# A change to a kernel

A Trainium2 kernel in raw Bass. Each change is traced through the code before it is run; then its result is given, and at the end why.

## The inputs

From the reference program:

~~~python
kernel_name = 'mk_xattn_ffn_d2_seqx_r8_f35d84'
~~~

The reference program's inputs, by name, type and shape:

~~~text
x: float32 [32, 128, 128]
ctx_1024: float32 [32, 77, 128]
L0_xattn_Wq: float32 [128, 128]
L0_xattn_bq: float32 [128]
L0_xattn_Wk: float32 [128, 128]
L0_xattn_bk: float32 [128]
L0_xattn_Wv: float32 [128, 128]
L0_xattn_bv: float32 [128]
L0_xattn_Wo: float32 [128, 128]
L0_xattn_bo: float32 [128]
L0_ffn_Wg: float32 [128, 16]
L0_ffn_w1: float32 [16, 128, 512]
L0_ffn_w2: float32 [16, 512, 128]
L1_ffn_W_up: float32 [512, 128]
L1_ffn_W_down: float32 [128, 512]
L1_ffn_W_q: float32 [512, 128]
L1_ffn_keys: float32 [4, 64, 2, 64]
L1_ffn_down_embed: float32 [512, 128]
L1_ffn_up_embed: float32 [512, 128]
~~~

## The kernel

This version passes the check below. Parts that the changes do not touch are left out, as marked.

~~~python
from contextlib import ExitStack
import numpy as np
import concourse.bass as bass
from concourse import mybir
F32 = mybir.dt.float32
BF16 = mybir.dt.bfloat16
U32 = mybir.dt.uint32
ALU = mybir.AluOpType
ACT = mybir.ActivationFunctionType
AXX = mybir.AxisListType.X
P = 128
D = 128
NT = 32
# ... lines 14 to 19 left out
DH = D // HEADS_A
KJ = TK // HEADS_A
KA = KJ * HEADS_A
NE = 16
CAP = NT * P // NE
F = 512
FC = F // P
NBUF = 4
HP = 4
NK = 64
TOP = 8
PE_N = 512
XI = PE_N // NK
LATE = 4
SUMS = TOP + (TOP - 1) * LATE
DENSE = XI * NK
WIDE = DENSE + SUMS
# ... lines 37 to 42 stand in the diff
class Steps:
    def __init__(self, eng, sem):
        self.eng, self.sem, self.n = eng, sem, 0
    def turn(self):
        self.eng.sem_clear(self.sem)
        self.n = 0
    def mark(self, ins):
        ins.then_inc(self.sem, 1)
        self.n += 1
        return self.n
    def need(self, n):
        self.eng.wait_ge(self.sem, n)
    def __call__(self, ins):
        self.need(self.mark(ins))
def program(nc, a):
    with ExitStack() as ctx:
        def sb(name, shape, dt=F32):
# ... lines 60 to 62 left out
        banks = ctx.enter_context(nc.psum_tensor("banks", [P, 8 * 512], F32))
        bank = [banks[:, n * 512:(n + 1) * 512] for n in range(8)]
        two = range(2)
# ... lines 66 to 70 left out
        before = sb("before", [P, P], BF16)
# ... lines 72 to 81 left out
        pp = [arena[:, 2 + p, 0:HP * WIDE].rearrange("p (h w) -> p h w", h=HP) for p in two]
# ... lines 83 to 100 left out
        w_down_t = sb("w_down_t", [P, FC, D])
        down_t = sb("down_t", [P, PE_N])
# ... lines 103 to 105 left out
        z1 = sb("z1", [P, 2 * HP * NK])
# ... lines 107 to 149 left out
        first = [sb(f"first{p}", [P, HP, 3 * TOP]) for p in two]
        sim_y = [sb(f"sim_y{p}", [P, HP - 1, NK]) for p in two]
        picked_all = sb("picked", [P, 2, HP * WIDE])
        picked = [picked_all[:, p, :].rearrange("p (h w) -> p h w", h=HP) for p in two]
        made_x = picked_all[:, :, :].rearrange("p o w -> p (o w)")[:, 0:NT * D].rearrange("p (n d) -> p n d", n=NT)
        xt = [sb(f"xt{p}", [P, P]) for p in two]
        h1 = [sb(f"h1{p}", [P, FC, P]) for p in two]
# ... lines 157 to 185 left out
        (down_mm, xt3_mm, xt3_ready, cxh_ready, sim_mm, sim_ready, score_mm, up_mm, h1_ready, near_ready, vv_ready,
         best_ready, own_ready, bexp_ready, norm_ready, pp_ready, picked_ready, weighed, silu_ready, tail_ready, wt_mm,
         out_mm, x4_ready) = map(sem, (
            "down_mm xt3_mm xt3_ready cxh_ready sim_mm sim_ready score_mm up_mm h1_ready near_ready vv_ready "
            "best_ready own_ready bexp_ready norm_ready pp_ready picked_ready weighed silu_ready tail_ready wt_mm "
            "out_mm x4_ready").split())
        xt_in = [sem(f"xt_in{p}") for p in two]
        wt_ready = [sem(f"wt_ready{p}") for p in two]
# ... lines 194 to 197 left out
        def results(p):
            return bank[4 * p + 3][:, P:P + D]
        def top_y(p):
            return sims(p)[:, 0][:, :, 0:TOP]
        def most(p):
# ... lines 203 to 207 left out
        FIRST = 0
# ... lines 209 to 221 left out
        def _(sp):
            begin(sp, (*x_in, *xe_in, *y_out, *xt_in), 16)
            def load_blocks(i):
                for p in two:
                    sp.wait_ge(x_in[p], 16 + 32 * i)
                    sp.dma_start(x_all[:, bass.ds(i * TT + p * BT, BT), :],
                                 x_rows[:, bass.ds(i * TT + p * BT, BT), :]).then_inc(x_in[p], 16)
                    sp.dma_start(ctx_t[:, bass.ds(i * TT + p * BT, BT), :],
# ... lines 230 to 232 left out
            sp.dma_start(wq1[:, :, :], a["w_q"].rearrange("(c q) d -> q c d", q=P)).then_inc(wts_z, 16)
            sp.dma_start(keys1[:, :, :], a["keys"]).then_inc(wts_z, 16)
            for b in range(NBUF):
                load_expert(sp, b, b)
            sp.dma_start(ctx_nat[:, :, :], a["ctx"].rearrange("b k d -> k b d")).then_inc(ctx_in, 16)
            for t, src in ((w_up_t[:, :], a["w_up_t"]), (w_down_t[:, :, :], a["w_down_t"].rearrange("(c i) d -> i c d", c=FC)),
                           (down_t[:, :], a["down_t"]), (up_e[:, :, :], a["up_e"].rearrange("(c i) d -> i c d", c=FC))):
                sp.dma_start(t, src).then_inc(wts_d, 16)
            with sp.Fori(2, NI) as i:
                load_blocks(i)
            for n in two:
                for p in two:
                    sp.wait_ge(scattered[n][p], 16 * BT * (NI // 2))
            def load_slots(i, b):
                sp.wait_ge(xe_in[b], 16 + 16 * i)
                sp.dma_start(xe[b][:, :, :],
                             a["slots"][bass.ds(i * NBUF * CAP + b * CAP, CAP), :].rearrange("(s p) d -> p s d", p=P)
                             ).then_inc(xe_in[b], 16)
            def experts(i, more):
                for b in range(NBUF):
                    if more:
                        sp.wait_ge(xet_mm, 1 + NBUF * i + b + 1)
                        load_slots(i + 1, b)
                    sp.wait_ge(y_ready, 1 + NBUF * i + b + 1)
                    sp.dma_start(a["made"][bass.ds(i * NBUF * CAP + b * CAP, CAP), :].rearrange("(s p) d -> p s d", p=P),
                                 ye[b % 2][:, :, :]).then_inc(y_out[b % 2], 16)
                    if more:
                        load_expert(sp, i * NBUF + NBUF + b, b)
            for b in range(NBUF):
                load_slots(0, b)
            with sp.Fori(0, NE // NBUF - 1) as i:
                experts(i, True)
# ... lines 265 to 271 stand in the diff
            def store_d(i):
                for p in two:
                    sp.wait_ge(x4_ready, 1 + 2 * i + p + 1)
# ... lines 275 to 281 stand in the diff
                load_d(i)
                store_d(i - 2)
            store_d(NT // 2 - 2)
            store_d(NT // 2 - 1)
            for p in two:
                sp.wait_ge(stored[p], 16 * (NT // 2))
        @block.gpsimd
        def _(pool):
            step = Steps(pool, pool_steps)
            step(pool.memset(ident[:, :], 0.0))
            step(pool.affine_select(out=ident[:, :], in_=ident[:, :], compare_op=ALU.not_equal, fill=1.0, base=0,
                                    pattern=[[-1, P]], channel_multiplier=1))
            hm = head_mask[:, :].rearrange("p (j h) -> p j h", j=KJ)
            step(pool.memset(head_mask[:, :], 1.0))
            step(pool.affine_select(out=hm, in_=hm, compare_op=ALU.is_ge, fill=0.0, base=0,
                                    pattern=[[0, KJ], [-DH, HEADS_A]], channel_multiplier=1))
            step(pool.affine_select(out=hm, in_=hm, compare_op=ALU.is_ge, fill=0.0, base=DH - 1,
# ... lines 299 to 315 left out
            def roots1(i):
# ... lines 317 to 321 left out
                step(pool.tensor_tensor(nb[:, :], mv[:, :, 0], rstd[:, :], ALU.mult))
                pool.tensor_scalar(nb[:, :], nb[:, :], -1.0, None, ALU.mult).then_inc(rstd1_ready, 1)
            def roots2(i):
# ... lines 325 to 329 left out
                step(pool.tensor_tensor(nb2[:, :], mv2[:, :, 0], rstd2[:, :], ALU.mult))
                pool.tensor_scalar(nb2[:, :], nb2[:, :], -1.0, None, ALU.mult).then_inc(rstd2_ready, 1)
# ... lines 332 to 338 left out
            def rows(i):
                tiles = slice(i * TT, i * TT + TT)
# ... lines 341 to 343 left out
                step(pool.tensor_scalar(row_f[:, :], e_less[:, :], float(CAP), float(NE * CAP), ALU.mult, ALU.add))
                step(pool.tensor_tensor(gather_row[:, tiles], row_f[:, :], loc[:, :], ALU.add))
                step(pool.tensor_tensor(row_f[:, :], gather_row[:, tiles], dump_row[:, tiles], ALU.subtract))
                step(pool.tensor_tensor(row_f[:, :], row_f[:, :], valid[:, :], ALU.mult))
# ... lines 348 to 381 left out
            def biases3(g):
# ... lines 383 to 386 left out
                step(pool.tensor_tensor(cnb[p][:, :], cmv3[p][:, :, 0], crstd[p][:, :], ALU.mult))
                pool.tensor_scalar(cnb[p][:, :], cnb[p][:, :], -1.0, None, ALU.mult).then_inc(crstd3_ready, 1)
            for p in two:
                pool.wait_ge(y_out[p], 16 + 16 * (NE // 2))
            hold(pool, made_row_ready, 1)
            gathers(0)
            gathers(1)
            gathers(2)
            gathers(3)
            for g in range(NB):
                biases3(g)
                if g + 4 < NB:
                    gathers(g + 4)
            def sums(i, p):
                pool.wait_ge(near_ready, 2 * i + p + 1)
                pool.tensor_tensor(vv[p][:, 0:HP - 1, 0:DENSE].rearrange("p h (i j) -> p h i j", i=XI),
# ... lines 403 to 419 stand in the diff
            for h in LAST_HEADS:
                pool.tensor_tensor(pp[1][:, h, :], pp[1][:, h, :], picked[1][:, h, :], ALU.mult).then_inc(weighed, 1)
        @block.scalar
        def _(act):
            begin(act, (*wt_ready, xet_ready, h1_ready))
            for t, name in ((wk_t, "wk_t"), (wv_t, "wv_t")):
                act.dma_start(t[:, :], a[name]).then_inc(wts_kv, 16)
            for t, src in ((bk[:, :], a["bk"].rearrange("(e o) -> e o", o=1)), (bv[:, :], a["bv"].rearrange("(e o) -> e o", o=1))):
                act.dma_start(t, src).then_inc(wts_kv, 16)
            for t, src in ((wq[:, :], a["wq"]), (wo_t[:, :], a["wo_t"]), (bq[:, :], a["bq"].rearrange("(e o) -> e o", o=1)),
                           (wg[:, :], a["wg"]),
                           (bo_rows[:, :], a["bo"].rearrange("(o e) -> o e", o=1).broadcast_to([KA, D]))):
                act.dma_start(t, src).then_inc(wts_a, 16)
            def copy(done, dst, src):
                act.activation(dst, src, ACT.Copy).then_inc(done, 1)
            def normalise(first, dst, scale, bias, done):
                for t in range(BT):
                    ins = act.activation(dst[:, t, :], x_all[:, first + t, :], ACT.Identity,
# ... lines 438 to 454 left out
            def exps(i, p):
                act.wait_ge(shift_ready, 2 * i + p + 1)
                act.activation(attn[p][:, :, :], attn[p][:, :, :], ACT.Exp, scale=DH ** -0.5).then_inc(exp_ready, 1)
# ... lines 458 to 472 left out
            def choice_exps(i):
                act.wait_ge(lshift_ready, i + 1)
                act.activation(lexp[:, :, :], lexp[:, :, :], ACT.Exp).then_inc(lexp_ready, 1)
            def turn(i, j, more):
                exps(i, 0)
                if j is not None:
                    slot_rows(j, 1)
                probabilities_out(i, 0)
                exps(i, 1)
                probabilities_out(i, 1)
                attended_out(i, 0)
                if more:
                    normalised(i + 1, 0)
                    normalised(i + 1, 1)
                attended_out(i, 1)
                if j is not None:
                    choice_exps(j)
                if more:
                    keys_out(i + 1, 0)
                    tokens_out(i + 1, 0)
                    keys_out(i + 1, 1)
                slot_rows(i, 0)
                if more:
                    tokens_out(i + 1, 1)
# ... lines 497 to 502 left out
            for i in range(NI):
                turn(i, i - 1 if i else None, i + 1 < NI)
# ... lines 505 to 509 left out
            with act.Fori(0, NE // NBUF) as i:
# ... lines 511 to 531 left out
            def roots2(g):
# ... lines 533 to 537 left out
                act.activation(cscale[p][:, :], cve2[p][:, :], ACT.Exp, scale=-0.5).then_inc(crstd2_ready, 1)
            def roots3(g):
# ... lines 540 to 544 left out
                act.activation(crstd[p][:, :], cve3[p][:, :], ACT.Exp, scale=-0.5).then_inc(croot3_ready, 1)
            def exps(g):
                p = g % 2
                act.wait_ge(crstd2_ready, g + 1)
                act.wait_ge(cbias_ready, g + 1)
                if g >= 2:
                    act.wait_ge(x3_ready, g - 1)
                for t in range(BT):
                    ins = act.activation(sc[p][:, t, :], sc[p][:, t, :], ACT.Exp, bias=cbias[p][:, t:t + 1],
                                         scale=cscale[p][:, t:t + 1], accum_out=csum[p][:, t:t + 1])
                ins.then_inc(cexp_ready, 1)
# ... lines 556 to 572 left out
            exps(0)
# ... lines 574 to 576 left out
            exps(1)
            tokens_out(2)
            probabilities_out(1)
            for g in range(NB - 2):
                roots3(g)
                roots2(g + 2)
                last_tokens(g)
                exps(g + 2)
                if g + 3 < NB:
                    tokens_out(g + 3)
                last_tokens_out(g)
                probabilities_out(g + 2)
            roots3(NB - 2)
            last_tokens(NB - 2)
            last_tokens_out(NB - 2)
            def similarities(i, p):
                act.wait_ge(sim_mm, 2 * i + p + 1)
                if i is not FIRST:
                    act.wait_ge(vv_ready, 2 * i - 2 + p + 1)
                act.activation(first[p][:, :, TOP:2 * TOP], sims(p)[:, 0, :, NK - XI:NK], ACT.Copy)
# ... lines 597 to 602 stand in the diff
                for p in two:
                    act.wait_ge(best_ready, 1 + 2 * i + p + 1)
                    act.activation(bexp[p][:, :, :], best[p][:, :, :], ACT.Exp).then_inc(bexp_ready, 1)
            def exps(i, p):
                act.wait_ge(best_ready, 1 + 2 * i + p + 1)
                if i is not FIRST:
                    act.wait_ge(wt_mm, 2 * i - 2 + p + 1)
                act.wait_ge(vv_ready, 2 * i + p + 1)
                act.wait_ge(own_ready, 2 * i + p + 1)
# ... lines 612 to 634 stand in the diff
                silus(i, 0)
# ... lines 636 to 655 stand in the diff
        @block.tensor
        def _(pe):
            begin(pe, (xet_mm, h_mm, y_mm, up_mm))
            pe.wait_ge(consts, 1)
            def tile(i, p, t):
                return x_all[:, i * TT + p * BT + t, :]
            def keys_values(i, p):
                blk = slice(i * TT + p * BT, i * TT + p * BT + BT)
                pe.wait_ge(x_in[p], 16 + 32 * i + 32)
                if i:
                    pe.wait_ge(u_ready, 2 * (i - 1) + p + 1)
                kv = bank[p][:, :].rearrange("p (v b k) -> p v b k", v=2, b=BT)
                pe.matmul(kv[:, 0], wk_t[:, :], ctx_t[:, blk, 0:KA], start=True, stop=True)
                pe.matmul(kv[:, 1], wv_t[:, :], ctx_t[:, blk, 0:KA], start=True, stop=True).then_inc(kv_mm, 1)
            def projected_keys(i, p):
                pe.wait_ge(km_ready, 2 * i + p + 1)
                pe.wait_ge(vm_ready, 2 * i + p + 1)
# ... lines 673 to 686 left out
            def scores(i, p):
                pe.wait_ge(xnt_ready, 2 * i + p + 1)
                pe.wait_ge(g_ready, 2 * i + p + 1)
                pe.wait_ge(wg_ready, 1)
                pe.matmul(bank[2 + p][:, 0:BT * KA], bq_rows[:, :], km[p][:, :, :].rearrange("p b k -> p (b k)"),
                          start=True, stop=False)
                for t in range(BT):
                    ins = pe.matmul(bank[2 + p][:, t * KA:(t + 1) * KA], xn_t[p][:, t, :], gk[p][:, t, :],
                                    start=False, stop=t == BT - 1)
                ins.then_inc(sc_mm, 1)
# ... lines 697 to 725 left out
            def places(i):
# ... lines 727 to 729 left out
                for t in range(TT - 1):
                    left = TT - 1 - t
                    pe.matmul(o[:, (t + 1) * NE:].rearrange("p (b e) -> p b e", b=left), ones_bf[:, :],
                              onehot[:, t:t + 1, :].broadcast_to([P, left, NE]), start=False, stop=False)
                if i:
                    pe.wait_ge(carry_ready, i)
                pe.matmul(o.rearrange("p (b e) -> p b e", b=TT), ones_bf[:, :],
                          carry[:, :].unsqueeze(1).broadcast_to([P, TT, NE]), start=False, stop=True).then_inc(loc_mm, 1)
# ... lines 738 to 747 left out
            def turn(i, j, more):
                scores(i, 0)
                if j is not None:
                    places(j)
                values(i, 0)
                scores(i, 1)
                probabilities_t(i, 0)
                values(i, 1)
                attention(i, 0)
                if more:
                    keys_values(i + 1, 0)
                probabilities_t(i, 1)
                attended_t(i, 0)
                if more:
                    keys_values(i + 1, 1)
                attention(i, 1)
                if more:
                    projected_keys(i + 1, 0)
                logits(i, 0)
                attended_t(i, 1)
                if more:
                    projected_keys(i + 1, 1)
                    tokens_t(i + 1, 0)
                logits(i, 1)
                if more:
                    tokens_t(i + 1, 1)
            for i in range(NI):
                turn(i, i - 1 if i else None, i + 1 < NI)
# ... lines 776 to 779 left out
            for s in two:
                for h in range(HP):
                    c, lo = s * 2 + h // 2, (h % 2) * NK
                    ins = pe.matmul(bank[1 + 4 * (h % 2)][:, c * NK:(c + 1) * NK], wq1[lo:lo + NK, c, :],
                                    keys1[lo:lo + NK, c, :], start=True, stop=True, skip_group_check=True)
# ... lines 785 to 791 left out
            with pe.Fori(0, NE // NBUF) as i:
# ... lines 793 to 798 left out
                def hidden(b):
                    pe.wait_ge(w_in[b], 32 * i + 32)
                    pe.wait_ge(xet_ready, 1 + NBUF * i + b + 1)
                    for c in range(FC):
                        ins = pe.matmul(bank[2 + 2 * (b % 2) + c // 2][:, (c % 2) * CAP:(c % 2 + 1) * CAP],
                                        w1[b][:, c * P:(c + 1) * P], xe_t[b % 2][:, :], start=True, stop=True)
                    ins.then_inc(h_mm, 1)
# ... lines 806 to 816 left out
                hidden(0)
                hidden(1)
                for b in range(2, NBUF):
                    slots_t(b)
                    make(b - 2)
                    hidden(b)
# ... lines 823 to 835 left out
            def scores(g):
                p = g % 2
                pe.wait_ge(cxnt_ready, g + 1)
                if g >= 2:
                    pe.wait_ge(cmax_ready, g - 1)
                for t in range(BT):
                    ins = pe.matmul(bank[4 * p + 1][:, t * TK:(t + 1) * TK], xn_t[p][:, t, :], ctx_t[:, g * BT + t, :],
                                    start=True, stop=True)
                ins.then_inc(csc_mm, 1)
# ... lines 845 to 866 left out
                    ins = pe.transpose(bank[4 * p + 3][:, t * P:(t + 1) * P], xh[p][:, t, :], ident[:, :])
                ins.then_inc(xt3_mm, 1)
            tokens_t(0)
            scores(0)
            tokens_t(1)
            probabilities_t(0)
            scores(1)
            for g in range(NB - 1):
                attention(g)
                if g:
                    last_tokens_t(g - 1)
                if g + 2 < NB:
                    tokens_t(g + 2)
                probabilities_t(g + 1)
                if g + 2 < NB:
                    scores(g + 2)
# ... lines 883 to 905 stand in the diff
                    pe.wait_ge(x4_ready, 1 + 2 * i - 2 + p + 1)
# ... lines 907 to 913 stand in the diff
                    pe.wait_ge(h1_ready, 1 + 2 * j + 2 + p + 1)
                for c in range(FC):
                    for h in range(HP):
                        n = P - 1 if c == FC - 1 and h > 0 else P
                        ins = pe.matmul(bank[4 * p][0:n, c * P:(c + 1) * P], pp[p][:, h, c * P:c * P + n], ident[:, :],
                                        is_transpose=True, start=h == 0, stop=h == HP - 1)
                ins.then_inc(wt_mm, 1)
            def add_experts(j, p, more=True):
                pe.wait_ge(wt_ready[p], 1 + j + 1)
                if more:
                    pe.wait_ge(picked_ready, 1 + 2 * j + 2 + p + 1)
# ... lines 925 to 959 stand in the diff
                for c in range(FC):
                    if h == 0 and c == FC - 1:
                        pe.wait_ge(tail_ready, NT)
                    rows = P - 1 if c == FC - 1 and h > 0 else P
                    ins = pe.matmul(bank[4][0:rows, c * P:(c + 1) * P], pp[1][:, h, c * P:c * P + rows], ident[:, :],
                                    is_transpose=True, start=False, stop=n == HP - 1, skip_group_check=True)
            ins.then_inc(wt_mm, 1)
            for p in two:
                add_experts(NT // 2 - 1, p, more=False)
        @block.vector
        def _(dve):
            begin(dve, (y_ready, x4_ready, best_ready, picked_ready))
            step = Steps(dve, dve_steps)
            def own_tile(i, p, t):
                return x_all[:, i * TT + p * BT + t, :]
            def own_statistics(i, p, bn, mv, done):
# ... lines 976 to 986 left out
            def keys_values(i, p):
# ... lines 988 to 992 left out
                for v, (dst, bias, done) in enumerate(((km, bk, km_ready), (vm, bv, vm_ready))):
                    dve.scalar_tensor_tensor(out=dst[p][:, :, :], in0=kv[:, v], scalar=bias[:, 0:1],
                                             in1=head_mask[:, :].unsqueeze(1).broadcast_to([P, BT, KA]),
                                             op0=ALU.add, op1=ALU.mult).then_inc(done, 1)
            def values(i, p):
# ... lines 998 to 1000 left out
                dve.scalar_tensor_tensor(out=uv[p][:, :, :], in0=bo_rows[:, :].unsqueeze(1).broadcast_to([KA, BT, D]),
                                         scalar=1.0 / HEADS_A,
                                         in1=bank[p][0:KA, :].rearrange("p (b d) -> p b d", b=BT),
                                         op0=ALU.mult, op1=ALU.add).then_inc(u_ready, 1)
            def shift(i, p):
# ... lines 1006 to 1011 left out
                dve.tensor_tensor(attn[p][:, :, :].rearrange("p b (j h) -> p b j h", j=KJ), s,
                                  m.unsqueeze(2).broadcast_to([P, BT, KJ, HEADS_A]), ALU.subtract).then_inc(shift_ready, 1)
            def divide(i, p):
# ... lines 1015 to 1019 left out
                dve.tensor_tensor(s, s, m.unsqueeze(2).broadcast_to([P, BT, KJ, HEADS_A]), ALU.mult).then_inc(attn_ready, 1)
# ... lines 1021 to 1029 left out
            def choices(i):
                lg = bank[7][:, 0:TT * NE].rearrange("p (b e) -> p b e", b=TT)
                numbers = expert_less[:, :].unsqueeze(1).broadcast_to([P, TT, NE])
# ... lines 1033 to 1037 left out
                step(dve.tensor_tensor(logit[:, :, :], lg, lmax[:, :].unsqueeze(2).broadcast_to([P, TT, NE]), ALU.subtract))
                step(dve.scalar_tensor_tensor(out=place[:, :, :], in0=logit[:, :, :], scalar=0.0, in1=numbers,
                                              op0=ALU.is_ge, op1=ALU.mult))
                step(dve.tensor_reduce(e_less[:, :], place[:, :, :], AXX, ALU.min))
                dve.tensor_tensor(onehot[:, :, :], numbers, e_less[:, :].unsqueeze(2).broadcast_to([P, TT, NE]),
                                  ALU.is_equal).then_inc(oh_ready, 1)
            def choice_shift(i):
# ... lines 1045 to 1047 left out
                dve.tensor_tensor(lexp[:, :, :], logit[:, :, :], rstd2[:, :].unsqueeze(2).broadcast_to([P, TT, NE]),
                                  ALU.mult).then_inc(lshift_ready, 1)
            def locations(i):
# ... lines 1051 to 1054 left out
                dve.tensor_tensor(place[:, :, :], onehot[:, :, :],
                                  bank[7][:, 256:256 + TT * NE].rearrange("p (b e) -> p b e", b=TT),
                                  ALU.mult).then_inc(loc_read, 1)
                dve.wait_ge(loc_read, i + 1)
                dve.tensor_reduce(loc[:, :], place[:, :, :], AXX, ALU.add).then_inc(loc_ready, 1)
            def gates(i):
# ... lines 1061 to 1064 left out
                step(dve.tensor_tensor(gate[:, i * TT:i * TT + TT], lsum[:, :], valid[:, :], ALU.mult))
            def turn(i, j, more):
                shift(i, 0)
                if j is not None:
                    locations(j)
                divide(i, 0)
                values(i, 0)
                shift(i, 1)
                if more:
                    statistics1(i + 1, 0)
                divide(i, 1)
                add_attention(i, 0)
                values(i, 1)
                statistics2(i, 0)
                if more:
                    keys_values(i + 1, 0)
                add_attention(i, 1)
                if more:
                    keys_values(i + 1, 1)
                statistics2(i, 1)
                if i + 2 < NI:
                    statistics1(i + 2, 1)
                if j is not None:
                    gates(j)
                choices(i)
                choice_shift(i)
            step.turn()
# ... lines 1092 to 1096 left out
            dve.tensor_copy(bq_rows[:, :], bq[:, :].broadcast_to([P, P])).then_inc(wg_ready, 1)
# ... lines 1098 to 1102 left out
            for i in range(NI):
                turn(i, i - 1 if i else None, i + 1 < NI)
            locations(NI - 1)
            dve.wait_ge(z_mm, 2 * HP)
            for r in two:
                put = z1[:, :].rearrange("p (c r k) -> p c r k", c=HP, r=2)[:, :, r]
# ... lines 1109 to 1113 left out
            with dve.Fori(0, NE // NBUF) as i:
# ... lines 1115 to 1133 left out
            def combine(g):
                dve.wait_ge(gathered[g], 16 * BT)
                for n in range(g * BT, g * BT + BT):
                    ins = dve.scalar_tensor_tensor(out=tile(n), in0=made_x[:, n, :], scalar=gate[:, n:n + 1],
                                                   in1=tile(n), op0=ALU.mult, op1=ALU.add)
# ... lines 1139 to 1157 left out
            def maximum(g):
# ... lines 1159 to 1162 left out
                step(dve.tensor_tensor(sc[p][:, :, :], bank[4 * p + 1][:, 0:BT * TK].rearrange("p (b k) -> p b k", b=BT),
                                       causal[:, :].unsqueeze(1).broadcast_to([P, BT, TK]), ALU.add))
                dve.tensor_reduce(cmax[p][:, :], sc[p][:, :, :], AXX, ALU.max, negate=True).then_inc(cmax_ready, 1)
            def biases(g):
# ... lines 1167 to 1169 left out
                dve.tensor_tensor(cbias[p][:, :], cmax[p][:, :], cscale[p][:, :], ALU.mult).then_inc(cbias_ready, 1)
# ... lines 1171 to 1174 left out
            def add_attention(g):
                p = g % 2
                dve.wait_ge(co_mm, g + 1)
                for t in range(BT):
                    n = g * BT + t
                    ins = dve.scalar_tensor_tensor(out=tile(n), in0=bank[4 * p + 3][:, t * D:(t + 1) * D],
                                                   scalar=csum[p][:, t:t + 1], in1=tile(n), op0=ALU.mult, op1=ALU.add)
                ins.then_inc(x3_ready, 1)
            step.turn()
# ... lines 1184 to 1205 left out
            def near_tops(i, p):
                hold(dve, sim_ready, 2 * i + p + 1)
                for h in range(HP):
                    ins = dve.max(first[p][:, h, 0:TOP], sims(p)[:, 0, h, 0:NK - XI])
                step(ins)
                for h in range(HP):
                    ins = dve.max(top_y(p)[:, h, :], sims(p)[:, 1, h, :])
                for h in range(HP):
                    ins = dve.max(first[p][:, h, 2 * TOP:3 * TOP], first[p][:, h, 0:2 * TOP])
                step(ins)
                step(dve.tensor_tensor(most(p), first[p][:, :, 2 * TOP], top_y(p)[:, :, 0], ALU.add))
                dve.tensor_tensor(near[p][:, :, :], first[p][:, :, :], most(p).unsqueeze(2).broadcast_to([P, HP, 3 * TOP]),
                                  ALU.subtract).then_inc(near_ready, 1)
            def own_sums(i, p):
                dve.wait_ge(near_ready, 2 * i + p + 1)
                dve.tensor_tensor(vv[p][:, HP - 1, 0:DENSE].rearrange("p (i j) -> p i j", i=XI),
                                  near[p][:, HP - 1, TOP:2 * TOP].unsqueeze(2).broadcast_to([P, XI, NK]),
                                  sims(p)[:, 1, HP - 1, :].unsqueeze(1).broadcast_to([P, XI, NK]),
                                  ALU.add).then_inc(own_ready, 1)
            def best_pairs(i, p):
                dve.wait_ge(near_ready, 2 * i + p + 1)
                top = top_y(p)
                dst = vv[p][:, :, DENSE:ROOM].rearrange("p h (s w) -> p h s w", s=2)
                firsts = near[p][:, :, :].rearrange("p h (s k) -> p h s k", s=3)[:, :, 0:3:2]
                dve.tensor_tensor(dst[:, :, :, 0:TOP], firsts[:, :, :, 0:1].broadcast_to([P, HP, 2, TOP]),
                                  top.unsqueeze(2).broadcast_to([P, HP, 2, TOP]), ALU.add)
                for s in two:
                    ins = dve.tensor_tensor(dst[:, :, s, TOP:SUMS].rearrange("p h (r c) -> p h r c", c=LATE),
                                            firsts[:, :, s, 1:TOP].unsqueeze(3).broadcast_to([P, HP, TOP - 1, LATE]),
                                            top[:, :, 0:LATE].unsqueeze(2).broadcast_to([P, HP, TOP - 1, LATE]), ALU.add)
                step(ins)
                for h in range(HP):
                    ins = dve.max(best[p][:, h, :], vv[p][:, h, WIDE:ROOM])
                ins.then_inc(best_ready, 1)
            def pick(i, p):
                dve.wait_ge(best_ready, 1 + 2 * i + p + 1)
                dve.wait_ge(vv_ready, 2 * i + p + 1)
                dve.wait_ge(own_ready, 2 * i + p + 1)
                dve.wait_ge(score_mm, 2 * i + p + 1)
                for h in range(HP):
                    ins = dve.scalar_tensor_tensor(out=picked[p][:, h, :], in0=vv[p][:, h, 0:WIDE],
                                                   scalar=best[p][:, h, TOP - 1:TOP], in1=scores_of(p),
                                                   op0=ALU.is_ge, op1=ALU.mult)
                ins.then_inc(picked_ready, 1)
            def norms(i, p):
                dve.wait_ge(bexp_ready, 2 * i + p + 1)
                step(dve.tensor_reduce(bsum[p][:, :], bexp[p][:, :, :], AXX, ALU.add))
                dve.reciprocal(bsum[p][:, :], bsum[p][:, :]).then_inc(norm_ready, 1)
            def tail(j, p, last=None):
                dve.wait_ge(silu_ready, 2 * j + p + 1 if last is None else NT + HP - 1)
                dve.tensor_reduce(pp[p][:, 0, PE_N - 1:PE_N], pp[p][:, :, PE_N - 1:WIDE], mybir.AxisListType.XY, ALU.add
                                  ).then_inc(tail_ready, 1)
            def result(j, p):
                dve.wait_ge(out_mm, 2 * j + p + 1)
                xs = x_all[:, bass.ds(2 * j + p, 1), :].rearrange("p o d -> p (o d)")
# ... lines 1261 to 1296 stand in the diff
            result(NT // 2 - 1, 1)
def kernel(**inputs):
    from concourse import bacc
    from concourse.bass_utils import run_bass_kernel_spmd
    i = {name: np.asarray(value) for name, value in inputs.items()}
    keys = i["L1_ffn_keys"].transpose(2, 0, 3, 1)
    keys = keys.reshape(2, HP // 2, 2 * NK, NK).reshape(HP, P, NK).transpose(1, 0, 2)
    arrays = {
        "x": i["x"], "ctx": i["ctx_1024"], "ctx_t": i["ctx_1024"].transpose(2, 0, 1),
        "wq": i["L0_xattn_Wq"], "wk_t": i["L0_xattn_Wk"].T, "wv_t": i["L0_xattn_Wv"].T, "wo_t": i["L0_xattn_Wo"].T,
        "bq": i["L0_xattn_bq"], "bk": i["L0_xattn_bk"], "bv": i["L0_xattn_bv"], "bo": i["L0_xattn_bo"],
        "wg": i["L0_ffn_Wg"], "w1": i["L0_ffn_w1"], "w2": i["L0_ffn_w2"],
        "w_up_t": i["L1_ffn_W_up"].T, "w_down_t": i["L1_ffn_W_down"].T, "w_q": i["L1_ffn_W_q"], "keys": keys,
        "down_t": i["L1_ffn_down_embed"].T, "up_e": i["L1_ffn_up_embed"],
    }
    arrays = {name: np.ascontiguousarray(value) for name, value in arrays.items()}
# ... lines 1313 to 1318 left out
    return run_bass_kernel_spmd(nc, [arrays], core_ids=[0]).results[0]["out"]
~~~

## The check

Each version is built for the chip and then run in the instruction-level simulator with its race detector on. The run must end, and the outputs must be finite and agree with the reference within bounds. A version can fail by a data race, a semaphore race, a deadlock, NaN or inf, wrong values, a read of memory that it has not written, or a refusal by the build. The simulator fills memory that was never written with NaN and refuses most reads of bytes that still belong to an earlier tile. The race detector takes semaphore waits and drains, with what follows from them, as order. Queue order serves between TensorE's matmuls and transposes, except in the row-tile case below; on another engine it does not order a compute instruction's write after an earlier compute instruction's read, whatever the distance. It also counts as data races, when nothing orders them, two engines on one PSUM bank and 32-partition quadrant, reads included; two matmuls from different row tiles of one tiling mode into one bank and quadrant; and two Pool instructions in which different Q7 cores both read or both write the same 16 partitions, the cores being counted from each operand's start partition. A wait on an engine's compute instruction covers its earlier compute instructions. Most reads of SBUF or PSUM bytes last written under another tensor's name are refused, padding included.

## Change 1, to the kernel above

~~~diff
--- before.py
+++ after.py
@@ -37,6 +37,7 @@
 ROOM = WIDE + SUMS
 HD = 1
 LAST_HEADS = (1, 2, 3, 0)
+HALVES = (slice(0, HP // 2), slice(HP // 2, HP))
 EPS = 1e-5
 MASKED = -1e30
 DUMP = NT * P
@@ -265,7 +266,8 @@
             experts(NE // NBUF - 1, False)
             def load_d(i):
                 for p in two:
-                    sp.wait_ge(up_mm, 1 + 2 * i)
+                    if i is not FIRST:
+                        sp.wait_ge(score_mm, 2 * i - 2 + p + 1)
                     sp.wait_ge(xt_in[p], 16 + 16 * i)
                     sp.dma_start(xt[p][:, :], x3_t[:, bass.ds(i * 2 + p, 1), :].rearrange("d o t -> d (o t)")
                                  ).then_inc(xt_in[p], 16)
@@ -275,7 +277,7 @@
                     sp.dma_start(out_rows[:, bass.ds(i * 2 + p, 1), :],
                                  x_all[:, bass.ds(i * 2 + p, 1), :]).then_inc(stored[p], 16)
             sp.wait_ge(xt3_ready, 1)
-            load_d(0)
+            load_d(FIRST)
             load_d(1)
             sp.wait_ge(xt3_ready, NB)
             with sp.Fori(2, NT // 2) as i:
@@ -403,17 +405,18 @@
                                    near[p][:, 0:HP - 1, TOP:2 * TOP].unsqueeze(3).broadcast_to([P, HP - 1, XI, NK]),
                                    sim_y[p][:, :, :].unsqueeze(2).broadcast_to([P, HP - 1, XI, NK]),
                                    ALU.add).then_inc(vv_ready, 1)
-            def weigh(i, p):
+            def weigh(i, p, heads=slice(0, HP)):
                 pool.wait_ge(pp_ready, 2 * i + p + 1)
                 pool.wait_ge(picked_ready, 1 + 2 * i + p + 1)
-                pool.tensor_tensor(pp[p][:, :, :], pp[p][:, :, :], picked[p][:, :, :], ALU.mult).then_inc(weighed, 1)
+                pool.tensor_tensor(pp[p][:, heads, :], pp[p][:, heads, :], picked[p][:, heads, :], ALU.mult).then_inc(weighed, 1)
+            sums(0, 0)
+            sums(0, 1)
             with pool.Fori(0, NT // 2 - 1) as i:
-                sums(i, 0)
-                sums(i, 1)
                 weigh(i, 0)
-                weigh(i, 1)
-            sums(NT // 2 - 1, 0)
-            sums(NT // 2 - 1, 1)
+                for heads in HALVES:
+                    weigh(i, 1, heads)
+                sums(i + 1, 0)
+                sums(i + 1, 1)
             weigh(NT // 2 - 1, 0)
             pool.wait_ge(pp_ready, NT)
             pool.wait_ge(picked_ready, 1 + NT)
@@ -597,6 +600,8 @@
                 copy(sim_ready, sim_y[p][:, :, :], sims(p)[:, 1, 0:HP - 1])
             def hidden(i, p):
                 act.wait_ge(up_mm, 1 + 2 * i + p + 1)
+                if i is not FIRST:
+                    act.wait_ge(down_mm, 2 * i - 2 + p + 1)
                 act.activation(h1[p][:, :, :], bank[4 * p][:, :].rearrange("p (c t) -> p c t", c=FC), ACT.Silu
                                ).then_inc(h1_ready, 1)
             def best_exps(i):
@@ -612,23 +617,21 @@
                 act.activation(pp[p][:, :, :], vv[p][:, :, 0:WIDE], ACT.Exp).then_inc(pp_ready, 1)
             def silus(i, p):
                 act.wait_ge(norm_ready, 2 * i + p + 1)
-                act.wait_ge(weighed, 2 * i + p + 1)
                 for h in range(HP):
+                    if h == 0 or p and h == HP // 2:
+                        act.wait_ge(weighed, 3 * i + p + 1 + (1 if h else 0))
                     ins = act.activation(pp[p][:, h, :], pp[p][:, h, :], ACT.Silu, scale=bsum[p][:, h:h + 1])
                 ins.then_inc(silu_ready, 1)
             def weights_out(i, p):
                 act.wait_ge(wt_mm, 2 * i + p + 1)
                 copy(wt_ready[p], w_t[p][:, :, :], bank[4 * p][:, :].rearrange("p (c t) -> p c t", c=FC))
-            def turn(i, j, more):
+            def turn(i, j, more, most=True):
                 if j is not None:
-                    silus(j, 1)
-                exps(i, 0)
+                    weights_out(j, 0)
                 best_exps(i)
                 if j is not None:
-                    weights_out(j, 0)
                     weights_out(j, 1)
                 if more:
-                    similarities(i + 1, 0)
                     similarities(i + 1, 1)
                 exps(i, 1)
                 act.preload_act_table(ACT.Silu)
@@ -636,20 +639,29 @@
                 if more:
                     hidden(i + 1, 0)
                     hidden(i + 1, 1)
-            similarities(0, 0)
-            similarities(0, 1)
+                    silus(i, 1)
+                    act.preload_act_table(ACT.Exp)
+                    exps(i + 1, 0)
+                    if most:
+                        similarities(i + 2, 0)
+            similarities(FIRST, 0)
+            similarities(FIRST, 1)
             roots3(NB - 1)
             last_tokens(NB - 1)
             last_tokens_out(NB - 1)
-            hidden(0, 0)
-            hidden(0, 1)
+            hidden(FIRST, 0)
+            hidden(FIRST, 1)
+            act.preload_act_table(ACT.Exp)
+            exps(FIRST, 0)
+            similarities(1, 0)
             turn(0, None, True)
-            with act.Fori(1, NT // 2 - 1) as i:
+            with act.Fori(1, NT // 2 - 2) as i:
                 turn(i, i - 1, True)
+            turn(NT // 2 - 2, NT // 2 - 3, True, most=False)
             turn(NT // 2 - 1, NT // 2 - 2, False)
             act.wait_ge(norm_ready, NT)
             for n, h in enumerate(LAST_HEADS):
-                act.wait_ge(weighed, NT + n)
+                act.wait_ge(weighed, 3 * (NT // 2 - 1) + 2 + n)
                 act.activation(pp[1][:, h, :], pp[1][:, h, :], ACT.Silu, scale=bsum[1][:, h:h + 1]).then_inc(silu_ready, 1)
             weights_out(NT // 2 - 1, 0)
             weights_out(NT // 2 - 1, 1)
@@ -883,23 +895,32 @@
             attention(NB - 1)
             last_tokens_t(NB - 2)
             pe.wait_ge(wts_d, 64)
-            def keys(i):
-                for p in two:
-                    pe.wait_ge(xt_in[p], 32 + 16 * i)
-                    pe.wait_ge(best_ready, 1 + 2 * i - 2 + p + 1 if i is not FIRST else 1)
-                    pe.matmul(bank[4 * p + 1][:, :], xt[p][:, :], z1[:, :], start=True, stop=True).then_inc(sim_mm, 1)
-            def up(i, p):
-                pe.wait_ge(h1_ready, 1 + 2 * i - 2 + p + 1 if i is not FIRST else 1)
+            def keys(i, p):
+                pe.wait_ge(xt_in[p], 32 + 16 * i)
+                if i is not FIRST:
+                    pe.wait_ge(best_ready, 1 + 2 * i - 2 + p + 1)
+                    pe.wait_ge(own_ready, 2 * i - 2 + p + 1)
+                pe.matmul(bank[4 * p + 1][:, :], xt[p][:, :], z1[:, :], start=True, stop=True).then_inc(sim_mm, 1)
+            def up(i, p, j=None):
+                if j is not None:
+                    pe.wait_ge(wt_ready[p], 1 + j + 1)
+                elif i is not FIRST:
+                    pe.wait_ge(h1_ready, 1 + 2 * i - 2 + p + 1)
                 for c in range(FC):
                     ins = pe.matmul(bank[4 * p][:, c * P:(c + 1) * P], w_up_t[:, c * P:(c + 1) * P], xt[p][:, :],
                                     start=True, stop=True)
                 ins.then_inc(up_mm, 1)
             def scores(i, p):
-                pe.wait_ge(picked_ready, 1 + 2 * i - 2 + p + 1 if i is not FIRST else 1)
-                pe.matmul(bank[4 * p + 2][:, :], xt[p][:, :], down_t[:, :], start=True, stop=True)
+                if i is not FIRST:
+                    pe.wait_ge(picked_ready, 1 + 2 * i - 2 + p + 1)
+                ins = pe.matmul(bank[4 * p + 2][:, :], xt[p][:, :], down_t[:, :], start=True, stop=True)
+                if i is not FIRST:
+                    ins.then_inc(score_mm, 1)
             def last_scores(p, first=False):
-                pe.matmul(bank[4 * p + 3][:, 0:SUMS], xt[p][:, :], down_t[:, PE_N - 1:PE_N].broadcast_to([P, SUMS]),
-                          start=first, stop=True, skip_group_check=True).then_inc(score_mm, 1)
+                ins = pe.matmul(bank[4 * p + 3][:, 0:SUMS], xt[p][:, :], down_t[:, PE_N - 1:PE_N].broadcast_to([P, SUMS]),
+                                start=first, stop=True, skip_group_check=True)
+                if first:
+                    ins.then_inc(score_mm, 1)
             def down(i, p):
                 pe.wait_ge(h1_ready, 1 + 2 * i + p + 1)
                 if i is not FIRST:
@@ -907,7 +928,8 @@
                 else:
                     pe.wait_ge(picked_ready, 1 + p + 1)
                 for c in range(FC):
-                    pe.matmul(results(p), h1[p][:, c, :], w_down_t[:, c, :], start=c == 0, stop=False)
+                    ins = pe.matmul(results(p), h1[p][:, c, :], w_down_t[:, c, :], start=c == 0, stop=False)
+                ins.then_inc(down_mm, 1)
             def back(j, p, more=True):
                 pe.wait_ge(tail_ready, 2 * j + p + 1)
                 if more:
@@ -925,35 +947,45 @@
                 for c in range(FC):
                     ins = pe.matmul(results(p), w_t[p][:, c, :], up_e[:, c, :], start=False, stop=c == FC - 1)
                 ins.then_inc(out_mm, 1)
-            def turn(i, j, more):
-                if j is not None:
-                    back(j, 0)
-                    back(j, 1)
-                if more:
-                    keys(i + 1)
+            def turn(i, j, more, most=True):
+                if more:
+                    up(i + 1, 0, j)
                 if j is not None:
                     add_experts(j, 0)
                     add_experts(j, 1)
+                if more:
+                    up(i + 1, 1, j)
                 for p in two:
                     down(i, p)
                     if more:
-                        scores(i + 1, p)
                         last_scores(p)
-                        up(i + 1, p)
+                if more:
+                    scores(i + 1, 0)
+                    scores(i + 1, 1)
+                back(i, 0, more)
+                if more:
+                    if most:
+                        keys(i + 2, 0)
+                    back(i, 1)
+                    if most:
+                        keys(i + 2, 1)
             pe.wait_ge(cmax_ready, NB)
-            keys(FIRST)
+            keys(FIRST, 0)
+            keys(FIRST, 1)
             for p in two:
                 scores(FIRST, p)
             last_tokens_t(NB - 1)
             pe.wait_ge(xt3_ready, NB)
             for p in two:
+                up(FIRST, p)
                 last_scores(p, first=True)
-                up(FIRST, p)
+            keys(1, 0)
+            keys(1, 1)
             turn(FIRST, None, True)
-            with pe.Fori(1, NT // 2 - 1) as i:
+            with pe.Fori(1, NT // 2 - 2) as i:
                 turn(i, i - 1, True)
+            turn(NT // 2 - 2, NT // 2 - 3, True, most=False)
             turn(NT // 2 - 1, NT // 2 - 2, False)
-            back(NT // 2 - 1, 0, more=False)
             pe.wait_ge(cleared, 1)
             for n, h in enumerate(LAST_HEADS):
                 pe.wait_ge(silu_ready, NT + n)
@@ -1261,36 +1293,37 @@
                 dve.tensor_tensor(xs, xs, results(p), ALU.add).then_inc(x4_ready, 1)
             def turn(i, j, more):
                 step.turn()
-                best_pairs(i, 1)
-                if j is not None:
-                    tail(j, 1)
-                pick(i, 0)
+                if more:
+                    near_tops(i + 1, 0)
                 norms(i, 0)
-                pick(i, 1)
                 if j is not None:
                     result(j, 0)
                 norms(i, 1)
                 if j is not None:
                     result(j, 1)
                 if more:
-                    near_tops(i + 1, 0)
-                    own_sums(i + 1, 0)
+                    near_tops(i + 1, 1)
                     best_pairs(i + 1, 0)
                 tail(i, 0)
                 if more:
-                    near_tops(i + 1, 1)
+                    own_sums(i + 1, 0)
+                    best_pairs(i + 1, 1)
                     own_sums(i + 1, 1)
+                    tail(i, 1)
+                    pick(i + 1, 0)
+                    pick(i + 1, 1)
             step.turn()
-            near_tops(0, 0)
-            own_sums(0, 0)
-            best_pairs(0, 0)
-            near_tops(0, 1)
-            own_sums(0, 1)
+            for p in two:
+                near_tops(FIRST, p)
+                best_pairs(FIRST, p)
+                own_sums(FIRST, p)
+            pick(FIRST, 0)
+            pick(FIRST, 1)
             turn(0, None, True)
             with dve.Fori(1, NT // 2 - 1) as i:
                 turn(i, i - 1, True)
             turn(NT // 2 - 1, NT // 2 - 2, False)
-            dve.wait_ge(h1_ready, 1 + NT)
+            dve.wait_ge(wt_ready[1], NT // 2)
             dve.memset(bank[4][:, :], 0.0).then_inc(cleared, 1)
             tail(NT // 2 - 1, 1, last=True)
             result(NT // 2 - 1, 0)
~~~

### Trace

1. The diff, in order.
- `HALVES` is two slices of two heads.
- SP `load_d` waits on `score_mm` instead of `up_mm` (xt).
- Pool: `weigh` takes heads, three `weighed` increments per i, `sums` one trip ahead (vv, picked, pp).
- ACT: `hidden` waits on `down_mm`, `silus` has new `weighed` counts, `turn` is reordered, and `exps(i+1,0)` and `similarities(i+2,0)` run early.
- PE: `keys` per p waits also on `own_ready`; `up` may wait on `wt_ready`; `score_mm` moves to `scores`; `down` marks `down_mm`; `turn` is reordered (banks 4p to 4p+3).
- DVE: `turn` is reordered, `pick` moves to the end of the turn before, and the memset of bank 4 waits on `wt_ready[1]`.

2. xt. Is `xt[p]` overwritten while PE reads it? Tile i-1 is read by `keys` (a turn earlier), `up`, `last_scores` and `scores`, in that PE order. `load_d(i)` waits for `score_mm` 2i-2+p+1. Counts: `last_scores(first=True)` gives 1 and 2; `scores(1,0)` gives 3 and `scores(1,1)` gives 4. `load_d(1)` waits for p+1, after `up(FIRST,p)`; `load_d(2)` waits for 3 and 4; `load_d(15)` for 29 and 30, given by `scores(14,*)`. The last reader is always covered.

3. `weighed`. Trip i gives 3i+1, 3i+2, 3i+3. `silus(i,0)` waits for 3i+1. `silus(i,1)` waits for 3i+2 at h=0 and 3i+3 at h=2. At i=0 these are 1, 2, 3; at i=14 they are 43, 44, 45. Then `weigh(15,0)` gives 46 and the last heads 47 to 50; ACT waits for 45+2+n = 47+n. While ACT works heads 0 and 1 of `pp[1]`, Pool writes heads 2 and 3, so they are disjoint.

4. h1 and bank 4p. `up(i+1,0)` now precedes `down(i,0)`, so can `hidden(i+1,0)` overwrite h1 too soon? It waits for `down_mm` 2(i+1)-2+p+1, which `down(i,p)` gives once each. For bank 4p, `up(i+1,p,j)` waits for `wt_ready[p]` j+2; that copy follows `back(j,p)`, which waited for `h1_ready` of tile i. At FIRST, `up(1,p)` waits for `h1_ready` 2+p. `back(i,p)` then waits for `h1_ready` 1+2i+2+p+1, meaning `hidden(i+1,p)` has read. `back(15,0,False)` lacks that wait, but no `up(16)` exists and `down(15,0)` waited for h1.

5. Banks 4p+2 and 4p+3. `last_scores(p)` writes columns 0:36 with start=False, after `down(i,p)`, whose first matmul has start=True. By the Trainium skill's PSUM page that clears the bank's bits, so columns 0:36 are overwritten, not added to. Has `pick(i,p)` read them first? `add_experts(i-1,p)` waits for `picked_ready` 1+2i+p+1, and FIRST waits for 1+p+1. `down(i,p)` waits for `x4_ready` of tile i-1 before replacing `results(p)`. `pick(i+1,p)` waits for `score_mm` 2i+3+p, and the matmul that gives it is later on PE than both `last_scores`, so both halves are complete. PE's next write to that bank waits for this pick.

6. Bank 4p+1. `keys(i,p)` waits for `best_ready` and `own_ready` of i-1. That covers `best_pairs` reading `top_y` and `own_sums` reading `sims`; ACT's reads precede `near_tops` through `sim_ready`. Order of marks: keys and similarities both go (0,0),(0,1),(1,0),(1,1),(2,0), so `sim_mm` and `sim_ready` count correctly. Tile 15 comes from turn 13, with `similarities(15,1)` in turn 14.

7. vv, the likeliest race. `best_pairs(i+1,0)` writes what `exps(i,0)` on ACT read: `near_tops(i+1,0)` holds for `similarities(i+1,0)`, now issued after `exps(i,0)`, and a wait covers earlier ACT work. For p=1, `similarities(i+1,1)` comes before `exps(i,1)`, so does `best_pairs(i+1,1)` race? In between stands `tail(i,0)`, waiting for `silus(i,0)`, which follows `exps(i,1)`. Closed, and `own_sums(i+1,1)` with it. Pool `sums(i+1,1)` has `near_ready`, which does not imply `exps(i,1)`; but Pool first ran `weigh(i,1)`, waiting for `pp_ready` 2i+2. Closed too. DVE's own `pick(i,p)` read is covered by the `step` waits in `near_tops(i+1,0)`, later on the same engine, and Pool gets it through `near_ready`.

8. Other buffers.
- picked: `pick(i+1,p)` follows `tail(i,p)`, whose silu waited for `weighed`.
- near and first: similarities waits for `vv_ready` of the former tile.
- best: both `bexp_ready` waits precede `best_pairs(i+1,0)`.
- bexp: `best_exps(i+1)` needs `best_ready` of i+1, after both norms.
- bsum: `norms(i+1,p)` follows `tail(i,p)`.
- pp: `exps` waits for `wt_mm` of i-1.
- w_t: `weights_out(i,p)` waits for `back(i,p)`, later on PE than `add_experts(i-1,p)`.

9. Is there a cycle? Turn i of PE: `up(i+1,0)` needs `weights_out(i-1,0)`, now first on ACT. `add_experts(i-1,1)` needs `best_exps(i)`, fed by DVE turn i-1. `down(i,0)` needs `result(i-1,0)`, behind `near_tops(i+1,0)` and `norms(i,0)`; these need `keys(i+1,0)` from PE turn i-1 and `best_exps(i)`. `back(i,0)` needs `tail(i,0)`, whose silu needs norm and weigh, and `hidden(i+1,0)`, needing `down(i,0)`. `keys(i+2,0)` needs `own_sums(i+1,0)`, after `tail(i,0)`, and `load_d(i+2)`, needing `scores(i+1,0)` from the same turn earlier and, through `store_d(i-1)`, `result(i-1,1)`. `back(i,1)` needs `silus(i,1)`, ahead of ACT's `exps(i+1,0)`. No edge points back. Start: `keys(1,p)` needs `load_d(1)`, `best_pairs(0,p)` and `own_sums(0,p)`, none of which needs a later PE instruction.

10. Ends. ACT and PE loop over 1..13, then 14 with most=False, then 15; DVE over 1..14, then 15; Pool over 0..14 with `sums(15)` in trip 14. `silu_ready` is 31 before the last heads, which give 32 to 35; PE waits for NT+n and the last tail for 35. `wt_ready[1]` is 1 from `begin` plus 15 copies = 16 = NT//2, so the memset of bank 4 follows `weights_out(14,1)`, hence `up(15,1)`, `hidden(15,1)` and `back(14,1)`. PE then waits for `cleared`.

11. Removed waits for value 1 at FIRST concern marks that `begin` makes; `cmax_ready`, `xt3_ready` and `xt_in` waits remain. The bodies of `begin`, `hold` and `most` are left out. Operands stay legal: Pool touches only SBUF, and the matmul shapes are unchanged.

12. No fault is found. The riskiest access is `sums(i+1,1)` and `best_pairs(i+1,1)` writing `vv[1]` after `exps(i,1)`; `pool.wait_ge(pp_ready, 2 * i + p + 1)` closes the first and the `silu_ready` wait in `tail(i, 0)` the second. The forecast is a pass, with the residue in the omitted helpers.

Verdict before the run: it passes the check (chance of passing: 86 in 100).

### Result

The version passed the check. It also gave the right result on a Trainium2 chip.

## Why change 1 passed

A near version failed with a data race:

~~~text
PsumBankConflict: PSUM bank conflict (core 0): PE WRITE(banks) and the earlier Activation READ(banks) both use PSUM bank 0, partitions 0-31, and nothing orders them: the earlier instruction is Activation instruction #279 and engine PE is only synchronized with Activation instructions through #278.
Prior Instruction I-1415 : ACT Activation wait:S[up_mm]>=2 out=[dt.float32@h10_sb_set:[[512, 128], [1, 512]]] in=[dt.float32@banks_set:[[4096, 128], [1, 512]], 0, 1, 0] func=ActivationFunctionType.Silu  update:S[h1_ready]++1
[cut]
~~~

From that version to this one:

~~~diff
--- before.py
+++ after.py
@@ -905,4 +905,6 @@
                 if j is not None:
                     pe.wait_ge(wt_ready[p], 1 + j + 1)
+                elif i is not FIRST:
+                    pe.wait_ge(h1_ready, 1 + 2 * i - 2 + p + 1)
                 for c in range(FC):
                     ins = pe.matmul(bank[4 * p][:, c * P:(c + 1) * P], w_up_t[:, c * P:(c + 1) * P], xt[p][:, :],
~~~

The tightest place is bank 4p under the new PE order, where `up(i + 1, p, j)` overwrites what `hidden(i, p)` reads. In later turns `pe.wait_ge(wt_ready[p], 1 + j + 1)` suffices. That copy follows `back(j, p)`, which waited for `h1_ready` 1+2j+2+p+1, the mark of `hidden(j + 1, p)`.

In the first turn `j` is None, so no weights copy stands in between. The `elif` branch closes that case: for `up(1, 0)` it waits for `h1_ready` >= 1+2-2+0+1 = 2. `begin` supplies 1 and `hidden(FIRST, 0)` the second.

The near version lacks only this branch. Its message names a PE write to bank 0 and the earlier Silu read that waited for `up_mm` >= 2, which is `hidden(FIRST, 0)`, instruction #279. PE was ordered only through #278. The message does not print the PE instruction; likely it is the first matmul of `up(1, 0)`.

The deciding rule is that two engines on one PSUM bank and quadrant must be ordered. The check, the message and the Trainium skill's PSUM page all state it; the page describes a hardware error, wrong reads and dropped writes. The near version on a chip: not run. This version gave the right result on one.

The trace in hindsight. Step 4 decided it: "At FIRST, `up(1,p)` waits for `h1_ready` 2+p" is the line the near version lacks, though step 12 ranked the `vv[1]` writes as riskier. Those recount as closed: `pp_ready` 2i+2 for Pool, `silus(i, 0)` after `exps(i, 1)` for DVE.

Step 2 is false in "`up`, `last_scores` and `scores`, in that PE order" for tile 0, where `scores(FIRST, p)` comes before `up(FIRST, p)`; `last_scores` is still last and gives 1 and 2, so its conclusion stands.

The counts 29 and 30, 47+n, 35 and 16 recount correctly. Steps 10 and 11 lean on the left-out body of `begin` for the starting 1, and step 6 on the left-out `hold`; the pass settles these doubts for the simulator.

To carry over. When a PSUM write is moved ahead of the work whose semaphore used to cover the bank's last reader, check the first trip separately: a wait that covers the reader through the previous tile's work does not exist there, and some other wait ahead of the write must cover the reader, for example on its own mark or on later compute work of its engine.
